# A change to a kernel

A Trainium2 kernel in raw Bass. Each change is traced through the code before it is run; then its result is given, and at the end why.

## The inputs

From the reference program:

~~~python
kernel_name = 'mk_seq_postln_d2_jaxref_r8_d3d2a6'
~~~

The reference program's inputs, by name, type and shape:

~~~text
L0_attn_x: float32 [2, 512, 512]
L0_attn_w_qkv: float32 [512, 768]
L0_attn_w_o: float32 [512, 512]
L0_ffn_bases: int8 [4, 512, 512]
L0_ffn_alphas: float32 [4, 512, 1]
L1_attn_in_proj_w: float32 [18560, 512]
L1_attn_conv_w: float32 [10240, 1, 4]
L1_attn_conv_b: float32 [10240]
L1_attn_dt_bias: float32 [128]
L1_attn_A_log: float32 [128]
L1_attn_D: float32 [128]
L1_attn_norm_w: float32 [8192]
L1_attn_out_w: float32 [512, 8192]
L1_ffn_base_W: float32 [512, 512]
L1_ffn_gate_W: float32 [28, 512]
L1_ffn_lora_A: float32 [28, 8, 512]
L1_ffn_lora_B: float32 [28, 512, 8]
~~~

## The kernel

This version passes the check below. Parts that the changes do not touch are left out, as marked.

~~~python
from contextlib import ExitStack
import numpy as np
import concourse.bass as bass
from concourse import mybir
F32 = mybir.dt.float32
F32R = mybir.dt.float32r
BF16 = mybir.dt.bfloat16
I8 = mybir.dt.int8
U32 = mybir.dt.uint32
ALU = mybir.AluOpType
ACT = mybir.ActivationFunctionType
AX_X = mybir.AxisListType.X
P = 128
SEQS, SEQ, DIM = 2, 512, 512
CHUNKS = SEQS * SEQ // P
CPS = SEQ // P
KT = DIM // P
# ... lines 18 to 24 left out
SSM_HEADS, HEAD_P, STATE, GROUPS, TAPS = 128, 64, 128, 8, 4
INNER = SSM_HEADS * HEAD_P
UNIT_HEADS = SSM_HEADS // GROUPS // 2
# ... lines 28 to 30 left out
STEPS = 2 * CHUNKS
# ... lines 32 to 39 left out
    def sb(self, name, shape, dt=F32, side=None):
        return self.ctx.enter_context(self.nc.sbuf_tensor(name, shape, dt, side=side))
    def ps(self, name, shape, dt=F32):
        return self.ctx.enter_context(self.nc.psum_tensor(name, shape, dt))
    def sem(self, name):
        return self.ctx.enter_context(self.nc.semaphore(name))
def wait(eng, sem, value):
    if not (isinstance(value, int) and value <= 0):
        eng.wait_ge(sem, value)
# ... lines 49 to 52 left out
def over(ap, n):
    p, a = ap.shape
    return ap.unsqueeze(2).to_broadcast([p, a, n])
# ... lines 56 to 64 left out
def attention(nc, d, keep):
    with ExitStack() as ctx:
# ... lines 67 to 116 left out
        k_done, exp_done, pv_done = n.sem("key_scores"), n.sem("exp_done"), n.sem("pv_done")
# ... lines 118 to 154 left out
        with nc.Block() as block:
# ... lines 156 to 170 left out
            def _(pe):
# ... lines 172 to 191 left out
                def flip_q(b, par, j):
                    for c in range(CPS):
                        src = qs[:, par, c, 2 * j:2 * j + 2].rearrange("p h n -> p (h n)")
                        last = pe.transpose(pF[0:ROWS, b, c * P:(c + 1) * P], src.bitcast(F32), ident[:])
                    last.then_inc(f_done, 1)
                def flip_k(b, par):
                    for c in range(CPS):
                        src = ks[:, par, c].rearrange("p u n -> p (u n)")
                        last = pe.transpose(pF[0:ROWS, b, c * P:(c + 1) * P], src.bitcast(F32), ident[:])
                    last.then_inc(f_done, 1)
                def flip_max(b):
                    for c in range(CPS):
                        src = mx[:, c].rearrange("p j n -> p (j n)")[:, 0:68]
# ... lines 205 to 289 left out
            def _(act):
                def empty_projection(c):
                    act.wait_ge(proj_done, c + 1)
                    src = (pF if c < CPS else pKO)[:, 2 * (c % 2):2 * (c % 2) + 2].rearrange("p a n -> p (a n)")
# ... lines 294 to 335 left out
            def _(dve):
# ... lines 337 to 369 left out
                def columns(it):
                    dve.wait_ge(*out_of(it, AHEAD[-1]))
                    at = mx[:, :, :, 0:4].rearrange("p c j (h two) -> p (c j) h two", two=2)
                    src = top[:].rearrange("p c (j h) -> p (c j) h", h=2)
# ... lines 374 to 407 left out
            def _(pool):
# ... lines 409 to 435 left out
                def rotate(it, par):
                    if isinstance(it, int):
                        src = qkv[:, it]
                    else:
                        src = qkv[:, bass.ds(it, 1)].rearrange("p a c n -> p (a c) n")
# ... lines 441 to 483 left out
        self.first = [("x", j, 0) for j in range(UT)] + [("bc", 0, 0), ("bc", 0, 1), ("bc", 1, 0)]
# ... lines 485 to 515 left out
            return sems["cb"], g * CHUNKS + event[1] + 1
# ... lines 517 to 533 left out
class Front:
# ... lines 535 to 545 left out
        self.cumB = n.sb("cum_all", [P, UNIT_HEADS, P])
        self.tab = n.sb("tables_in", [P, 2, 3, CHUNKS, 2 * UNIT_HEADS])
# ... lines 548 to 551 left out
        self.in_staged, self.in_cum, self.in_tables = n.sem("in_staged"), n.sem("in_cum"), n.sem("in_tables")
# ... lines 553 to 569 left out
        first = (g + ahead) * 2 * UNIT_HEADS
# ... lines 571 to 582 left out
    def exps(self, sp, exp_rows, dst, sem, g, k):
# ... lines 584 to 604 left out
    def activate(self, act, event, index, par):
        kind, j, b = event
        act.wait_ge(self.taps, (TAPS - 1) * (index + 1))
        if kind == "x":
            dst, src = tile_of(self.X, b, j), self.conv[:, par].rearrange("p (q t) -> p q t", t=P)
        else:
            dst, src = self.BC[:, j, b * SEQ:(b + 1) * SEQ], self.conv[:, par]
# ... lines 612 to 637 left out
class Ahead:
    def __init__(self, nc, n, front):
# ... lines 640 to 658 left out
        self.stats_done, self.var_done, self.rstd_done = n.sem("stats4"), n.sem("var4"), n.sem("rstd4")
# ... lines 660 to 665 left out
    def load_lora(self, sp, w):
        for i, (lo, hi) in enumerate(self.HALVES):
            sp.dma_start(self.lora[0:hi - lo, i], w[lo:hi, :]).then_inc(self.in_b4, 16)
    def high_part(self, act, k):
        act.wait_ge(self.in_w4[k], 16)
        act.activation(self.high[k], self.raw[k], ACT.Copy).then_inc(self.w4_high, 1)
    def low_part(self, pool, k, gate_done):
# ... lines 673 to 675 left out
        pool.tensor_tensor(self.low[k], self.raw[k], self.high[k].bitcast(F32), ALU.subtract).then_inc(self.w4_low, 1)
    def moments(self, dve, i, src):
        dve.bn_stats(self.stats[:, i % 2], src).then_inc(self.stats_done, 1)
        dve.wait_ge(self.stats_done, 2 * i + 1)
        dve.bn_aggr(self.mv[:, i], self.stats[:, i % 2]).then_inc(self.stats_done, 1)
        dve.wait_ge(self.stats_done, 2 * i + 2)
        dve.tensor_scalar(self.mv[:, i, 1:2], self.mv[:, i, 1:2], EPS, None, ALU.add).then_inc(self.var_done, 1)
# ... lines 683 to 685 left out
    def norm(self, dve, i, dst, sem):
        dve.wait_ge(self.rstd_done, i + 1)
        dve.tensor_scalar(dst, dst, self.mv[:, i, 0:1], self.rstd[:, i:i + 1], ALU.subtract, ALU.mult).then_inc(sem, 1)
def layer0_tail(nc, d, keep):
    with ExitStack() as ctx:
# ... lines 691 to 702 left out
        head_small = n.sb("head_small", [P, 4])
# ... lines 704 to 708 left out
            aT = n1.sb("srcT", [P, 2, 2, KT, P], F32R)
        dt = n.sb("dt", [P, SEQS * SEQ])
# ... lines 711 to 718 stand in the diff
        in_dt, in_head = n.sem("in_dt"), n.sem("in_head")
        const2 = n.sem("const2")
        flipped, flip_out, mm_done, sum_done = n.sem("flipped"), n.sem("flip_out"), n.sem("mm_done"), n.sem("sum_done")
        stats_done, var_done, rstd_done, norm_done = n.sem("stats_done"), n.sem("var_done"), n.sem("rstd_done"), n.sem("norm2_done")
        high2, w_dt_high, w_dt_low = n.sem("src_high"), n.sem("w_dt_high_done"), n.sem("w_dt_low_done")
        w_lin_high, w_lin_low = n.sem("w_lin_high"), n.sem("w_lin_low")
        dt_done, soft, scan = n.sem("dt_done"), n.sem("softplus_steps"), n.sem("decay_steps")
# ... lines 726 to 728 left out
        def source(stage, c, k):
            if stage == 0:
                b, cc = divmod(c, CPS)
# ... lines 732 to 734 left out
        with nc.Block() as block:
            @block.sync
            def _(sp):
                sp.dma_start(w_dt[:], d["w_dt"]).then_inc(in_dt, 16)
                sp.dma_start(head_small[:, 0:2], d["head_small"]).then_inc(in_head, 16)
# ... lines 740 to 750 left out
                for u in range(2 * GROUPS):
                    sp.dma_start(keep["cum_dram"][u].rearrange("c h t -> h c t"),
                                 cum[u * UNIT_HEADS:(u + 1) * UNIT_HEADS, :].rearrange("h (c t) -> h c t", c=CHUNKS)
                                 ).then_inc(to_dram, 16)
                for i in (0, 1):
                    sp.wait_ge(th_out, (i + 1) * CHUNKS)
                    sp.dma_start(keep["table_dram"][:, i], tables[:, i]).then_inc(to_dram, 16)
                sp.dma_start(keep["last_dram"], tables[P - 1:P, 0]).then_inc(to_dram, 16)
# ... lines 759 to 767 left out
            def _(pe):
                fills = 0
                def flip(stage, c):
# ... lines 771 to 773 left out
                    wait(pe, flip_out, fills - 1)
                    for k in range(KT):
                        last = pe.transpose(pT[:, fills % 2, k * P:(k + 1) * P], source(stage, c, k), ident[:])
                    last.then_inc(flipped, 1)
                    fills += 1
                def product(stage, c):
                    i = stage * CHUNKS + c
                    pe.wait_ge(flip_out, i + 1)
# ... lines 782 to 794 left out
                def channels(lo, hi):
                    for i in range(lo, hi):
                        wait(pe, front.taps, (TAPS - 1) * (i - 1))
                        front.project(pe, PLAN.first[i], i % 2, 0, 0)
                pe.wait_ge(flip_out, 3 * CHUNKS)
# ... lines 800 to 802 left out
                for b in range(SEQS):
                    cols = slice(b * SEQ, (b + 1) * SEQ)
                    split_product(pe, pD[:, b], [lambda k, w=w: w[:, k] for w in (dt_high, dt_low)],
                                  [lambda k, x=x: x[:, k, cols] for x in (x_high, x_low)], KT).then_inc(dt_done, 1)
                channels(2, BEFORE_TABLES)
# ... lines 808 to 817 stand in the diff
            def _(act):
                for i in range(3 * CHUNKS):
                    if 2 <= i < 2 + KT:
                        act.activation(w_parts[1][0][:, i - 2], wq_t[:, i - 2], ACT.Copy).then_inc(w_lin_high, 1)
                    if i == CHUNKS:
                        act.wait_ge(in_dt, 16)
                        act.activation(dt_high[:], w_dt[:], ACT.Copy).then_inc(w_dt_high, 1)
                    act.wait_ge(flipped, i + 1)
                    src = pT[:, i % 2].rearrange("p (k t) -> p k t", k=KT)
# ... lines 827 to 832 left out
                    act.activation(dst, src, ACT.Copy).then_inc(high2, 1)
# ... lines 834 to 845 left out
                act.activation(dt[:], both, ACT.Identity, bias=head_small[:, 0:1]).then_inc(soft, 1)
                act.wait_ge(soft, 1)
                act.activation(dabs[:], dt[:], ACT.Abs).then_inc(soft, 1)
                act.wait_ge(soft, 2)
                act.activation(dabs[:], dabs[:], ACT.Exp, scale=-1.0).then_inc(soft, 1)
# ... lines 851 to 865 stand in the diff
                for i in range(BEFORE_TABLES, len(PLAN.first) + 1):
                    channel(i)
            @block.vector
# ... lines 869 to 875 stand in the diff
                    dve.wait_ge(mm_done, i + 1)
                    wait(dve, norm_done, i - CHUNKS + 1)
                    dve.tensor_tensor(dst[:, c], pM[:, i % 2], res[:, c], ALU.add).then_inc(sum_done, 1)
                    dve.wait_ge(sum_done, i + 1)
                    dve.bn_stats(stats[:, i % 2], dst[:, c]).then_inc(stats_done, 1)
                    dve.wait_ge(stats_done, 2 * i + 1)
                    dve.bn_aggr(mv[:, i], stats[:, i % 2]).then_inc(stats_done, 1)
                    dve.wait_ge(stats_done, 2 * i + 2)
                    dve.tensor_scalar(ve[:, i:i + 1], mv[:, i, 1:2], EPS, None, ALU.add).then_inc(var_done, 1)
                def norm(i):
                    stage, c = divmod(i, CHUNKS)
                    dst = x0 if stage == 0 else acc
                    dve.wait_ge(rstd_done, i + 1)
                    dve.tensor_scalar(dst[:, c], dst[:, c], mv[:, i, 0:1], rstd[:, i:i + 1],
                                      ALU.subtract, ALU.mult).then_inc(norm_done, 1)
                def low_part(i):
# ... lines 892 to 898 left out
                    dve.tensor_tensor(low, pT[:, i % 2].rearrange("p (k t) -> p k t", k=KT), high.bitcast(F32),
                                      ALU.subtract).then_inc(flip_out, 1)
                low_part(0)
                for i in range(2 * CHUNKS):
# ... lines 903 to 912 left out
                    elif i == CHUNKS + 1:
                        dve.wait_ge(w_dt_high, 1)
                        dve.tensor_tensor(dt_low[:], w_dt[:], dt_high[:].bitcast(F32), ALU.subtract).then_inc(w_dt_low, 1)
# ... lines 916 to 925 left out
                dve.wait_ge(soft, 5)
                dve.scalar_tensor_tensor(dt[:], dt[:], 0.0, dabs[:], ALU.max, ALU.add).then_inc(scan, 1)
# ... lines 928 to 951 left out
class Experts:
# ... lines 953 to 958 left out
        self.pT, self.pB, self.pS, self.pH = banks
# ... lines 960 to 980 left out
        self.flipped, self.flip_out = n.sem("flipped4"), n.sem("flip_out4")
# ... lines 982 to 1008 left out
        for i, (lo, hi) in enumerate(self.ahead.HALVES):
# ... lines 1010 to 1012 left out
        for i, (lo, hi) in enumerate(self.ahead.HALVES):
# ... lines 1014 to 1041 left out
        for i, (lo, hi) in enumerate(self.ahead.HALVES):
# ... lines 1043 to 1058 left out
    def choose(self, dve, c):
# ... lines 1060 to 1076 left out
        dve.tensor_scalar(self.gates[:, par, 0], self.iota[:], p[:, 0:1], p[:, 5:6], ALU.is_equal, ALU.mult).then_inc(self.pick_steps, 1)
        then(dve.tensor_scalar(self.gates[:, par, 1], self.iota[:], p[:, 1:2], p[:, 6:7], ALU.is_equal, ALU.mult), 9)
        dve.scalar_tensor_tensor(self.gates[:, par, 0], self.gates[:, par, 0], 1.0, self.gates[:, par, 1],
                                 ALU.mult, ALU.add).then_inc(self.gate_sum, 1)
        dve.wait_ge(self.gate_sum, c + 1)
        wait(dve, self.hflip, c - 1)
        dve.scalar_tensor_tensor(self.h[:, par].rearrange("p (e r) -> p e r", r=RANK),
                                 self.side[:, par, EXPERTS:].rearrange("p (e r) -> p e r", r=RANK), LORA_SCALE,
                                 over(self.gates[:, par, 0], RANK), ALU.mult, ALU.mult).then_inc(self.h_done, 1)
    def finish(self, dve, c):
        dve.wait_ge(self.base_done, c + 1)
        dve.tensor_tensor(self.z[:, c], self.pB[:, c % 2], self.x3[:, c], ALU.add).then_inc(self.z_done, 1)
# ... lines 1089 to 1100 left out
def mixer(nc, d, keep, out):
    with ExitStack() as ctx:
# ... lines 1103 to 1105 left out
        X, SG, BC, cumB, tab, skip, p_mix = front.X, front.SG, front.BC, front.cumB, front.tab, front.skip, front.p_mix
# ... lines 1107 to 1109 left out
        cb = n.sb("cb", [P, CHUNKS, P])
        causal = n.sb("causal", [P, P])
        decay = keep["wq_t"][:].rearrange("p k n -> p (k n)").rearrange("p (a h t) -> p a h t", a=2, h=UNIT_HEADS)
# ... lines 1113 to 1119 stand in the diff
        ysq = n.sb("y_squares", [P, UT, P])
        one = n.sb("one_column", [P, 1])
        ssq = n.sb("sum_squares", [P, CHUNKS])
# ... lines 1123 to 1128 left out
        p_gate, p_intra = p_gate_intra[:, 0], p_gate_intra[:, 1]
        p_inter, p_state = p_inter_state[:, 0], p_inter_state[:, 1]
        p_out, p_flip = n.ps("p_out", [P, 512]), n.ps("p_flip", [P, 512])
        in_staged, in_cum, in_tables, in_small = front.in_staged, front.in_cum, front.in_tables, front.in_small
        mix_done, taps, conv_done = front.mix_done, front.taps, front.conv_done
        const3 = n.sem("const3")
# ... lines 1135 to 1146 stand in the diff
        st_done, state_steps, state_done = n.sem("st_done"), n.sem("state_steps"), n.sem("state_done")
        intra_done, y_sum, y_done = n.sem("intra_done"), n.sem("y_sum"), n.sem("y_done")
        sq_done, ms_done, rms_done = n.sem("sq_done"), n.sem("ms_done"), n.sem("rms_done")
        out_done, out_free = n.sem("out_done"), n.sem("out_free")
        out_scaled, acc_done = n.sem("out_scaled"), n.sem("acc_done")
        experts = Experts(nc, n, d, keep, out, (p_inter_state, p_gate_intra, p_mix, p_flip))
# ... lines 1153 to 1161 left out
        def n_feeds(g, k):
            return g * (2 * PER_HALF) + sum(feeds(i % CHUNKS) for i in range(k))
        def n_decays(g, k):
            return g * (2 * SEQS * (CPS - 2)) + sum(feeds(i % CHUNKS) and carries(i % CHUNKS) for i in range(k))
        def step(g, k):
            return g * STEPS + k
# ... lines 1168 to 1174 left out
        with nc.Block() as block:
            @block.sync
            def _(sp):
                def group(g, first, last):
                    for k in range(STEPS):
                        half, c = divmod(k, CHUNKS)
                        s = step(g, k)
                        if k + 1 < STEPS or not last:
                            sp.wait_ge(arg_done, s + 1)
# ... lines 1184 to 1193 left out
                        if k == 2 and not last:
                            sp.wait_ge(exp_done, step(g, 0) + 1)
                            wait(sp, xskip_done, step(g, 0))
# ... lines 1197 to 1228 left out
            def _(pe):
                freed = {"taps": taps, "cb": cb_done}
                def flip_x(g, k):
                    c = k % CHUNKS
                    src = chunk_of(X, c // CPS, c % CPS)
# ... lines 1234 to 1237 left out
                def project_out(g, k):
                    s, half = step(g, k), k // CHUNKS
                    if k % CHUNKS == 0:
                        pe.wait_ge(out_split, (g * 2 + half + 1) * UT)
                    pe.wait_ge(y_split, s + 1)
                    wait(pe, out_free, s)
                    split_product(pe, p_out[:], [lambda j, i=i: yT[:, i, j] for i in range(2)],
                                  [lambda j, i=i: wo[:, i, j] for i in range(2)], UT).then_inc(out_done, 1)
# ... lines 1246 to 1263 left out
                def group(g, first, last):
                    for k in range(STEPS):
# ... lines 1266 to 1269 left out
                        before = None if first and k == 0 else (g if k else g - 1, (k - 1) % STEPS)
# ... lines 1271 to 1281 left out
                        if c == 0:
                            if before:
                                project_gate(s)
                                project_out(*before)
# ... lines 1286 to 1297 left out
                        else:
# ... lines 1299 to 1302 left out
                            if carries(c):
                                pe.wait_ge(state_done, n_feeds(g, k))
                                wait(pe, xskip_done, s)
# ... lines 1306 to 1308 left out
                                                  state[:, 2 * j:2 * j + 2].rearrange("p h e -> p (h e)"),
                                                  BC[:, 1, cols], start=True, stop=True)
# ... lines 1311 to 1318 stand in the diff
                                pe.wait_ge(cb_done, g * CHUNKS + c + 1)
                            wait(pe, state_done, n_feeds(g, k))
                            pe.matmul(p_state[:], Btok[:, c], xs[:].rearrange("p h e -> p (h e)"),
                                      start=True, stop=True).then_inc(st_done, 1)
# ... lines 1323 to 1337 stand in the diff
                groups(pe, group)
                pe.wait_ge(ms_read, GROUPS * STEPS - 1)
                experts.flip(pe, 0)
                pe.wait_ge(state_done, n_feeds(GROUPS, 0))
                experts.flip(pe, 1)
                project_out(GROUPS - 1, STEPS - 1)
                pe.wait_ge(flip_out, GROUPS * STEPS)
                square_sums(GROUPS - 1, STEPS - 1, p_flip)
# ... lines 1346 to 1350 left out
            def _(act):
                def gate_high_part(unit, j):
# ... lines 1353 to 1355 left out
                    act.activation(wg[:, 0, j].rearrange("p k n -> p (k n)"), staged[:, j], ACT.Copy).then_inc(gate_high, 1)
                def out_high_part(unit, half):
                    act.wait_ge(in_staged, unit * 32 + 32)
                    for j in range(UT):
                        at_ = UT * (TAPS + 1) + j
                        act.activation(wo[:, 0, j], staged[:, j], ACT.Copy, scale=small[:, half, at_:at_ + 1]).then_inc(out_high, 1)
                for j in range(UT):
# ... lines 1363 to 1371 stand in the diff
                    wait(act, out_done, s)
                    act.activation(yT[:, 0].rearrange("p j t -> p (j t)"), p_intra, ACT.Copy).then_inc(y_high, 1)
                def square_y(g, k):
                    act.wait_ge(y_split, step(g, k) + 1)
                    wait(act, ms_mm, step(g, k))
                    act.activation(ysq[:].rearrange("p j t -> p (j t)"), p_intra, ACT.Square).then_inc(sq_done, 1)
                def keep_half(g, k):
                    act.wait_ge(out_done, step(g, k) + 1)
                    wait(act, acc_done, (g - 1) * CHUNKS + k + 1)
                    act.activation(half_out[:, k % CHUNKS], p_out[:], ACT.Copy).then_inc(out_free, 1)
                def scale_out(g, c):
                    act.wait_ge(out_free, step(g, CHUNKS + c) + 1)
                    act.wait_ge(rms_done, g * CHUNKS + c + 1)
                    act.activation(half_out[:, c], half_out[:, c], ACT.Copy, scale=rms[:, c:c + 1]).then_inc(out_scaled, 1)
# ... lines 1386 to 1403 stand in the diff
                    phase, j = gate_tile(s)
                    act.wait_ge(gate_done, s + AHEAD + 1)
# ... lines 1406 to 1408 left out
                def channels_of(e, index, par, g, k):
                    if e[0] == "x":
                        act.wait_ge(xskip_done, step(g, k) + 1)
# ... lines 1412 to 1414 left out
                def group(g, first, last):
                    for k in range(STEPS):
                        half, c = divmod(k, CHUNKS)
                        s = step(g, k)
                        before = None if first and k == 0 else (g if k else g - 1, (k - 1) % STEPS)
                        target = 1 - half if c >= CPS else half
                        convs = [(i, e) for i, e in enumerate(PLAN.events(g, k, last)) if e[0][0] != "cb"]
# ... lines 1422 to 1427 left out
                        if c == 0:
                            if before:
                                late = [e for e in PLAN.events(*before, False) if e[0][0] != "cb"]
                                for e, _, index in late:
                                    channels_of(e, index, PLAN.conv_parity(before[1], e), *before)
                                square_y(*before)
# ... lines 1434 to 1466 left out
                        if c == CHUNKS - 1:
# ... lines 1468 to 1472 left out
                            if not (last and half):
                                decay_exps(s + 1, (k + 1) % STEPS, 0, UNIT_HEADS // 2)
                                high_y(g, k)
                                decay_exps(s + 1, (k + 1) % STEPS, UNIT_HEADS // 2)
                            if not half:
                                keep_half(*before)
# ... lines 1479 to 1485 left out
                        if before[1] < CHUNKS:
                            keep_half(*before)
# ... lines 1488 to 1503 left out
            def _(dve):
                dve.memset(neg_half[:], -0.5).then_inc(const3, 1)
                dve.memset(one[:], 1.0).then_inc(const3, 1)
                def out_low_part(unit, half):
                    for j in range(UT):
                        at_ = UT * (TAPS + 1) + j
# ... lines 1510 to 1534 stand in the diff
                    dve.tensor_tensor(yT[:, 1].rearrange("p j t -> p (j t)"), p_intra,
                                      yT[:, 0].rearrange("p j t -> p (j t)").bitcast(F32), ALU.subtract).then_inc(y_split, 1)
                def mean_square(g, k, src=p_inter):
                    half, c = divmod(k, CHUNKS)
                    dve.wait_ge(ms_mm, step(g, k) + 1)
                    if half == 0:
                        dve.tensor_copy(ssq[:, c:c + 1], src[:, 0:1]).then_inc(ms_read, 1)
                        return
                    dve.tensor_scalar(mean_sq[:, c, 0:1], src[:, 0:1], ssq[:, c:c + 1], 1.0 / GROUP_W,
                                      ALU.add, ALU.mult).then_inc(ms_read, 1)
                    dve.wait_ge(ms_read, step(g, k) + 1)
                    dve.tensor_scalar(mean_sq[:, c, 1:2], mean_sq[:, c, 0:1], EPS, None, ALU.add).then_inc(ms_done, 1)
                def out_halves(g, k):
                    c = k % CHUNKS
                    dve.wait_ge(out_done, step(g, k) + 1)
                    dve.tensor_tensor(half_out[:, c], p_out[:], half_out[:, c], ALU.add).then_inc(out_free, 1)
                def out_sum(g, c):
                    dve.wait_ge(out_free, step(g, CHUNKS + c) + 1)
# ... lines 1553 to 1555 left out
                    dve.scalar_tensor_tensor(acc[:, c], half_out[:, c], rms[:, c:c + 1], acc[:, c],
                                             ALU.mult, ALU.add).then_inc(acc_done, 1)
                def skip_part(g, k):
                    half, c = divmod(k, CHUNKS)
                    src = chunk_of(X, c // CPS, c % CPS)
                    for j in range(UT):
                        gain = skip[:, g % 2, half, j:j + 1]
                        if carries(c):
                            m = dve.scalar_tensor_tensor(xskip[:, j], src[:, j], gain, p_inter[:, j * P:(j + 1) * P],
                                                         ALU.mult, ALU.add)
                        else:
                            m = dve.tensor_scalar(xskip[:, j], src[:, j], gain, None, ALU.mult)
                    m.then_inc(xskip_done, 1)
                def make_y(g, k):
                    s, c = step(g, k), k % CHUNKS
                    dve.wait_ge(intra_done, s + 1)
                    dve.wait_ge(xskip_done, s + 1)
                    dve.tensor_tensor(p_intra[:], p_intra[:], xskip[:].rearrange("p j t -> p (j t)"),
                                      ALU.add).then_inc(y_sum, 1)
                    dve.wait_ge(sg_done, (s // CPS + 1) * CPS)
                    dve.wait_ge(y_sum, s + 1)
                    tiles = p_intra.rearrange("p (j t) -> p j t", t=P)
                    dve.tensor_tensor(tiles, tiles, chunk_of(SG, c // CPS, c % CPS), ALU.mult).then_inc(y_done, 1)
# ... lines 1579 to 1584 left out
                def group(g, first, last):
                    for k in range(STEPS):
                        half, c = divmod(k, CHUNKS)
                        s = step(g, k)
                        mine = slice(half * UNIT_HEADS, (half + 1) * UNIT_HEADS)
                        events = PLAN.events(g, k, last)
                        before = None if first and k == 0 else (g if k else g - 1, (k - 1) % STEPS)
                        older = None if first and k < 2 else (g if k > 1 else g - 1, (k - 2) % STEPS)
                        if c == 0 and before:
                            y_low_part(*before)
                        if older:
# ... lines 1596 to 1610 stand in the diff
                            nc_ = n_carries(g, k)
                            dve.wait_ge(inter_done, nc_ + 1)
                            dve.wait_ge(in_exp, (nc_ + 1) * 32)
                            dve.tensor_tensor(p_inter[:], p_inter[:], ecum[:].rearrange("p j t -> p (j t)"),
                                              ALU.mult).then_inc(carried_done, 1)
                            dve.wait_ge(carried_done, nc_ + 1)
                            skip_part(g, k)
                            if feeds(c):
                                if k == 1:
                                    dve.wait_ge(exps_done, g + 1)
                                dve.tensor_tensor(state[:], state[:], over(exps[:, 1, c, mine], HEAD_P),
                                                  ALU.mult).then_inc(state_steps, 1)
# ... lines 1623 to 1633 stand in the diff
                            for i, (e, fill, index) in enumerate(events):
                                if e[0] != "cb":
                                    front.run_taps(dve, e, index, PLAN.parity(k, i), PLAN.conv_parity(k, e),
# ... lines 1637 to 1650 left out
                        if feeds(c):
                            nf = n_feeds(g, k)
                            flat = state[:].rearrange("p h e -> p (h e)")
                            dve.wait_ge(st_done, nf + 1)
                            if carries(c):
                                dve.wait_ge(state_steps, n_decays(g, k) + 1)
                                dve.tensor_tensor(flat, p_state[:], flat, ALU.add).then_inc(state_done, 1)
# ... lines 1658 to 1669 left out
                mean_square(GROUPS - 1, STEPS - 1, p_flip)
# ... lines 1671 to 1680 left out
            def _(pool):
# ... lines 1682 to 1684 left out
                                   pattern=[[1, P]], channel_multiplier=-1).then_inc(const3, 1)
                def gate_low_part(unit, j):
                    pool.wait_ge(gate_high, unit * UT + j + 1)
# ... lines 1688 to 1693 stand in the diff
                    c = k % CHUNKS
                    pool.wait_ge(ms_done, g * CHUNKS + c + 1)
                    pool.tensor_tensor(rms[:, c:c + 1], mean_sq[:, c, 1:2], neg_half[:], ALU.pow).then_inc(rms_done, 1)
                def add_out(g, c):
                    at_ = g * CHUNKS + c
                    pool.wait_ge(out_scaled, at_ + 1)
                    pool.tensor_tensor(acc[:, c], acc[:, c], half_out[:, c], ALU.add).then_inc(acc_done, 1)
                def sum_squares(s):
                    pool.wait_ge(sq_done, s + 1)
                    pool.tensor_tensor(ysq[:, 0:2], ysq[:, 0:2], ysq[:, 2:4], ALU.add).then_inc(sq_sum, 1)
                    pool.wait_ge(sq_sum, s * 2 + 1)
                    pool.tensor_tensor(ysq[:, 0], ysq[:, 0], ysq[:, 1], ALU.add).then_inc(sq_sum, 1)
                def group(g, first, last):
                    for k in range(STEPS):
                        half, c = divmod(k, CHUNKS)
# ... lines 1709 to 1737 stand in the diff
                            add_out(g, c - 3)
                        if k in (1, 2, 3) and not first:
# ... lines 1740 to 1752 left out
                inverse_rms(GROUPS - 1, STEPS - 2)
                sum_squares(GROUPS * STEPS - 1)
                inverse_rms(GROUPS - 1, STEPS - 1)
# ... lines 1756 to 1760 left out
def build(nc, d, out):
    cum_rows = nc.dram_tensor("cum_rows", [GROUPS, 2, CHUNKS, UNIT_HEADS * P], F32, kind="Internal").ap()
    exp_rows = nc.dram_tensor("exp_rows", [GROUPS, 2, CHUNKS, UNIT_HEADS * P], F32, kind="Internal").ap()
# ... lines 1764 to 1840 left out
~~~

## The check

Each version is built for the chip and then run in the instruction-level simulator with its race detector on. The run must end, and the outputs must be finite and agree with the reference within bounds. A version can fail by a data race, a semaphore race, a deadlock, NaN or inf, wrong values, a read of memory that it has not written, or a refusal by the build. The simulator fills memory that was never written with NaN and refuses most reads of bytes that still belong to an earlier tile. The race detector takes semaphore waits and drains, with what follows from them, as order. Queue order serves between TensorE's matmuls and transposes, except in the row-tile case below; on another engine it does not order a compute instruction's write after an earlier compute instruction's read, whatever the distance. It also counts as data races, when nothing orders them, two engines on one PSUM bank and 32-partition quadrant, reads included; two matmuls from different row tiles of one tiling mode into one bank and quadrant; and two Pool instructions in which different Q7 cores both read or both write the same 16 partitions, the cores being counted from each operand's start partition. A wait on an engine's compute instruction covers its earlier compute instructions. Most reads of SBUF or PSUM bytes last written under another tensor's name are refused, padding included.

## Change 1, to the kernel above

~~~diff
--- before.py
+++ after.py
@@ -711,8 +711,7 @@
         dabs = n.sb("dt_abs", [P, SEQS * SEQ])
         cum = n.sb("cum", [P, SEQS * SEQ])
         tables = n.sb("tables", [P, 2, CHUNKS, SSM_HEADS])
-        cumT, log_dtT = tables[:, 0], tables[:, 1]
-        log_dt = dt
+        cumT, dtT = tables[:, 0], tables[:, 1]
         pT = n.ps("pT2", [P, 2, 512])
         pM = n.ps("pM2", [P, 2, 512])
         pD = n.ps("pD2", [P, 2, 512])
@@ -808,10 +807,8 @@
                 pe.wait_ge(scan, CHUNKS + 1)
                 for i in range(2 * CHUNKS):
                     c = i % CHUNKS
-                    if i == CHUNKS:
-                        pe.wait_ge(soft, 6)
                     wait(pe, th_out, i - 1)
-                    src = (cum if i < CHUNKS else log_dt)[:, c * P:(c + 1) * P]
+                    src = (cum if i < CHUNKS else dt)[:, c * P:(c + 1) * P]
                     pe.transpose(pT[:, i % 2, 0:P], src, ident[:]).then_inc(th_done, 1)
                 channels(BEFORE_TABLES, len(PLAN.first))
             @block.scalar
@@ -851,15 +848,12 @@
                 act.wait_ge(soft, 3)
                 act.activation(head_small[:, 2:3], head_small[:, 1:2], ACT.Exp).then_inc(soft, 1)
                 act.activation(dabs[:], dabs[:], ACT.Ln, bias=1.0).then_inc(soft, 1)
-                act.wait_ge(const2, 3)
-                act.wait_ge(stats_done, 4 * CHUNKS + 1)
-                act.activation(log_dt[:], dt[:], ACT.Ln, bias=head_small[:, 3:4]).then_inc(soft, 1)
                 front.activate(act, PLAN.first[0], 0, 0)
                 for i in range(2, BEFORE_TABLES):
                     channel(i)
                 for i in range(2 * CHUNKS):
                     act.wait_ge(th_done, i + 1)
-                    act.activation((cumT if i < CHUNKS else log_dtT)[:, i % CHUNKS], pT[:, i % 2, 0:P],
+                    act.activation((cumT if i < CHUNKS else dtT)[:, i % CHUNKS], pT[:, i % 2, 0:P],
                                    ACT.Copy).then_inc(th_out, 1)
                 act.wait_ge(scan, CHUNKS + 1)
                 act.activation(dabs[:], cum[:], ACT.Exp).then_inc(exp_rows_done, 1)
@@ -869,7 +863,6 @@
             def _(dve):
                 dve.memset(neg_half[:], -0.5).then_inc(const2, 1)
                 dve.memset(ones[:], 1.0).then_inc(const2, 1)
-                dve.memset(head_small[:, 3:4], 1e-30).then_inc(const2, 1)
                 def residual(i):
                     stage, c = divmod(i, CHUNKS)
                     dst, res = x0 if stage == 0 else acc, x0
@@ -1113,7 +1106,10 @@
         logs = n.sb("end_logs", [P, CHUNKS, 2 * UNIT_HEADS])
         exps = n.sb("group_exps", [P, 2, CHUNKS, 2 * UNIT_HEADS])
         state = n.sb("state", [P, UNIT_HEADS, HEAD_P])
-        xtok = n.sb("x_tokens", [P, 2, UNIT_HEADS, HEAD_P])
+        neg = n.sb("minus_cum", [P, 2, CHUNKS, 2 * UNIT_HEADS])
+        dtend = n.sb("group_dt_end", [P, CHUNKS, 2 * UNIT_HEADS])
+        xtok = n.sb("x_tokens", [P, UNIT_HEADS, HEAD_P])
+        xdt = n.sb("x_dt", [P, UNIT_HEADS, HEAD_P])
         xs = n.sb("x_to_state", [P, UNIT_HEADS, HEAD_P])
         xskip = n.sb("x_skip", [P, UT, P])
         ecum = n.sb("exp_cum", [P, UT, P])
@@ -1135,12 +1131,12 @@
         gate_high, gate_split = n.sem("gate_high"), n.sem("gate_split")
         out_high, out_split = n.sem("out_high"), n.sem("out_split")
         y_high = n.sem("y_high")
-        logs_done, exps_done = n.sem("end_logs_done"), n.sem("exps_done")
+        logs_done, exps_done, dtend_done = n.sem("end_logs_done"), n.sem("exps_done"), n.sem("dt_end_done")
         arg_done, exp_done, decay_done = n.sem("arg_done"), n.sem("decay_exp_done"), n.sem("decay_done")
         flip_done, flip_out = n.sem("flip_done"), n.sem("flip_emptied")
         in_exp, y_split = n.sem("in_exp"), n.sem("y_split")
         sq_sum, ms_mm, ms_read = n.sem("squares_summed"), n.sem("ms_product"), n.sem("ms_read")
-        xs_done, xskip_done = n.sem("xs_done"), n.sem("xskip_done")
+        xs_done, xdt_done, xskip_done = n.sem("xs_done"), n.sem("xdt_done"), n.sem("xskip_done")
         gate_done, sg_done = n.sem("gate_done"), n.sem("sg_done")
         cb_done = n.sem("cb_done")
         inter_done, carried_done = n.sem("inter_done"), n.sem("carried_done")
@@ -1311,8 +1307,7 @@
                                 m.then_inc(inter_done, 1)
                             for i, e in convs:
                                 conv_event(i, e)
-                            if c < CHUNKS - 1:
-                                project_out(*before)
+                            project_out(*before)
                         if feeds(c):
                             pe.wait_ge(xs_done, n_feeds(g, k) + 1)
                             if half == 0:
@@ -1323,15 +1318,13 @@
                         if (k + 1) % CPS:
                             flip_x(g, k + 1)
                         pe.wait_ge(decay_done, s + 1)
-                        pe.wait_ge(flip_out, s + 1)
+                        pe.wait_ge(xdt_done, s + 1)
                         wait(pe, sq_done, s)
                         for h in range(UNIT_HEADS):
                             j, a = divmod(h, 2)
-                            m = pe.matmul(p_intra[a * HEAD_P:(a + 1) * HEAD_P, j * P:(j + 1) * P], xtok[:, k % 2, h],
+                            m = pe.matmul(p_intra[a * HEAD_P:(a + 1) * HEAD_P, j * P:(j + 1) * P], xdt[:, h],
                                           decay[:, k % 2, h], start=True, stop=True)
                         m.then_inc(intra_done, 1)
-                        if c == CHUNKS - 1:
-                            project_out(*before)
                         if before:
                             wait(pe, xskip_done, s + 1)
                             square_sums(*before, p_inter)
@@ -1363,9 +1356,8 @@
                     gate_high_part(0, j)
                 def empty_x(g, k):
                     act.wait_ge(flip_done, step(g, k) + 1)
-                    wait(act, intra_done, step(g, k) - 1)
-                    wait(act, xs_done, n_feeds(g, k - 1) if k else n_feeds(g - 1, STEPS - 1))
-                    act.activation(xtok[:, k % 2].rearrange("p h e -> p (h e)"), p_flip[:], ACT.Copy).then_inc(flip_out, 1)
+                    wait(act, xdt_done, step(g, k))
+                    act.activation(xtok[:].rearrange("p h e -> p (h e)"), p_flip[:], ACT.Copy).then_inc(flip_out, 1)
                 def high_y(g, k):
                     s = step(g, k)
                     act.wait_ge(y_done, s + 1)
@@ -1386,18 +1378,19 @@
                 def group_exps(g):
                     act.wait_ge(logs_done, 2 * g + 2)
                     wait(act, state_steps, n_decays(g, 0))
-                    wait(act, xs_done, n_feeds(g, 0))
+                    wait(act, dtend_done, g)
                     act.activation(exps[:, 0].rearrange("p c h -> p (c h)"),
                                    logs[:].rearrange("p c h -> p (c h)"), ACT.Exp)
                     act.activation(exps[:, 1].rearrange("p c h -> p (c h)"),
                                    tab[:, g % 2, 2].rearrange("p c h -> p (c h)"), ACT.Exp).then_inc(exps_done, 1)
                 def decay_exps(s, k, lo=0, hi=UNIT_HEADS):
                     half, c = divmod(k, CHUNKS)
-                    act.wait_ge(arg_done, s + 1)
+                    if lo == 0:
+                        act.wait_ge(arg_done, s + 1)
                     for h in range(lo, hi):
                         head = half * UNIT_HEADS + h
                         m = act.activation(decay[:, k % 2, h], decay[:, k % 2, h], ACT.Exp,
-                                           bias=tab[:, s // STEPS % 2, 1, c, head:head + 1])
+                                           bias=neg[:, s // STEPS % 2, c, head:head + 1])
                     if hi == UNIT_HEADS:
                         m.then_inc(exp_done, 1)
                 def silu_gate(s):
@@ -1510,25 +1503,12 @@
                         dve.wait_ge(out_high, unit * UT + j + 1)
                         dve.scalar_tensor_tensor(wo[:, 1, j], staged[:, j], small[:, half, at_:at_ + 1],
                                                  wo[:, 0, j].bitcast(F32), ALU.mult, ALU.subtract).then_inc(out_split, 1)
-                def end_logs(g):
-                    dve.wait_ge(in_tables, g * 80 + 80)
-                    wait(dve, exps_done, g)
-                    dve.tensor_tensor(logs[:], tab[:, g % 2, 2], tab[:, g % 2, 0], ALU.subtract).then_inc(logs_done, 1)
-                    dve.wait_ge(logs_done, 2 * g + 1)
-                    dve.tensor_tensor(logs[:], logs[:], tab[:, g % 2, 1], ALU.add).then_inc(logs_done, 1)
-                def arguments(s, k):
-                    half, c = divmod(k, CHUNKS)
-                    dve.wait_ge(in_cum, s * 16 + 16)
-                    if k == 0:
-                        dve.wait_ge(in_tables, s // STEPS * 80 + 80)
-                    wait(dve, intra_done, s - 1)
-                    for h in range(UNIT_HEADS):
-                        head = half * UNIT_HEADS + h
-                        own = tab[:, s // STEPS % 2, 0, c, head:head + 1]
-                        m = dve.tensor_scalar(decay[:, k % 2, h], cumB[:, h], own, own, ALU.min, ALU.subtract)
-                    m.then_inc(arg_done, 1)
-                end_logs(0)
-                arguments(0, 0)
+                def decayed(g, k):
+                    c = k % CHUNKS
+                    dve.wait_ge(exp_done, step(g, k) + 1)
+                    dve.wait_ge(cb_done, g * CHUNKS + (c + 1 if k < CHUNKS else CHUNKS))
+                    dve.tensor_tensor(decay[:, k % 2], decay[:, k % 2], cb[:, c].unsqueeze(1).to_broadcast([P, UNIT_HEADS, P]),
+                                      ALU.mult).then_inc(decay_done, 1)
                 dve.wait_ge(const3, 4)
                 def y_low_part(g, k):
                     dve.wait_ge(y_high, step(g, k) + 1)
@@ -1596,15 +1576,11 @@
                             mean_square(*older)
                         if older and older[1] >= CHUNKS:
                             out_halves(*older)
-                        if c > 1 and not (last and k == STEPS - 1):
-                            arguments(s + 1, (k + 1) % STEPS)
                         if half == 0:
                             bank = PLAN.parity(k, 0)
                             dve.wait_ge(mix_done, events[0][1] + 1)
                             dve.tensor_copy(Btok[:, c], p_mix[:, bank, 0:P])
                             dve.tensor_tensor(cb[:, c], p_mix[:, bank, P:2 * P], causal[:], ALU.mult).then_inc(cb_done, 1)
-                        if c < 2:
-                            arguments(s + 1, k + 1)
                         if c and before:
                             y_low_part(*before)
                         if carries(c):
@@ -1623,11 +1599,12 @@
                         else:
                             dve.wait_ge(conv_done, len(PLAN.first) if first and k == 0 else
                                         PLAN.ready(g, k - 1, ("x", UT - 1, c // CPS)))
+                            if not s:
+                                dve.wait_ge(in_tables, 80)
                             skip_part(g, k)
                         if last and half and c > 1:
                             out_sum(g, c - 2)
-                        if k == STEPS - 1 and not last:
-                            end_logs(g + 1)
+                        decayed(g, k)
                         if half and c in (1, 2) and not last:
                             front.bc_high_part(dve, g * 5 + 6, c - 1)
                         def taps_of(events):
@@ -1688,6 +1665,24 @@
                     pool.tensor_tensor(wg[:, 1, j].rearrange("p k n -> p (k n)"), staged[:, j],
                                        wg[:, 0, j].rearrange("p k n -> p (k n)").bitcast(F32),
                                        ALU.subtract).then_inc(gate_split, 1)
+                def end_logs(g):
+                    pool.wait_ge(in_tables, g * 80 + 80)
+                    wait(pool, exps_done, g)
+                    pool.tensor_tensor(logs[:], tab[:, g % 2, 2], tab[:, g % 2, 0], ALU.subtract).then_inc(logs_done, 1)
+                    pool.tensor_scalar(neg[:, g % 2], tab[:, g % 2, 0], -1.0, None, ALU.mult).then_inc(logs_done, 1)
+                def arguments(s, k):
+                    half, c = divmod(k, CHUNKS)
+                    mine = slice(half * UNIT_HEADS, (half + 1) * UNIT_HEADS)
+                    pool.wait_ge(in_cum, s * 16 + 16)
+                    wait(pool, intra_done, s - 1)
+                    pool.tensor_tensor(decay[:, k % 2], cumB[:], over(tab[:, s // STEPS % 2, 0, c, mine], P),
+                                       ALU.min).then_inc(arg_done, 1)
+                def dt_end(g):
+                    pool.wait_ge(exps_done, g + 1)
+                    pool.tensor_tensor(dtend[:], tab[:, g % 2, 1], exps[:, 0], ALU.mult).then_inc(dtend_done, 1)
+                    pool.wait_ge(dtend_done, g + 1)
+                end_logs(0)
+                arguments(0, 0)
                 for j in range(UT):
                     gate_low_part(0, j)
                 def inverse_rms(g, k):
@@ -1709,29 +1704,27 @@
                         s = step(g, k)
                         mine = slice(half * UNIT_HEADS, (half + 1) * UNIT_HEADS)
                         before = (g if k else g - 1, (k - 1) % STEPS)
-                        if k == 0:
-                            pool.wait_ge(exps_done, g + 1)
                         older = (g if k > 1 else g - 1, (k - 2) % STEPS)
                         def to_state():
                             wait(pool, st_done, n_feeds(g, k))
-                            pool.tensor_tensor(xs[:], xtok[:, k % 2], over(exps[:, 0, c, mine], HEAD_P),
+                            pool.tensor_tensor(xs[:], xtok[:], over(dtend[:, c, mine], HEAD_P),
                                                ALU.mult).then_inc(xs_done, 1)
-                        def decayed():
-                            if not (first and k < 2) and older[1] >= CHUNKS:
-                                inverse_rms(*older)
-                            pool.wait_ge(exp_done, s + 1)
-                            if half == 0:
-                                pool.wait_ge(cb_done, g * CHUNKS + c + 1)
-                            pool.tensor_tensor(decay[:, k % 2], decay[:, k % 2],
-                                               cb[:, c].unsqueeze(1).to_broadcast([P, UNIT_HEADS, P]),
-                                               ALU.mult).then_inc(decay_done, 1)
-                        if c % CPS == 0:
-                            decayed()
+                        def to_scores():
+                            wait(pool, intra_done, s)
+                            pool.tensor_tensor(xdt[:], xtok[:], over(tab[:, g % 2, 1, c, mine], HEAD_P),
+                                               ALU.mult).then_inc(xdt_done, 1)
+                        if k == 0:
+                            dt_end(g)
+                        pool.wait_ge(flip_out, s + 1)
                         if feeds(c):
-                            pool.wait_ge(flip_out, s + 1)
                             to_state()
-                        if c % CPS:
-                            decayed()
+                        to_scores()
+                        if not (last and k == STEPS - 1):
+                            arguments(s + 1, (k + 1) % STEPS)
+                        if not (first and k < 2) and older[1] >= CHUNKS:
+                            inverse_rms(*older)
+                        if k == STEPS - 2 and not last:
+                            end_logs(g + 1)
                         if not (first and k == 0):
                             sum_squares(s - 1)
                         if half and c > 2 and not last:
~~~

### Trace

1. Diff in order.
 - layer0_tail: `log_dt` goes and table 1 holds plain `dt`.
 - PE drops `soft` 6. ACT drops its waits on const2 3 and stats_done 33, and the Ln. DVE drops the third const2 memset.
 - mixer: `neg` [P,2,8,16], `dtend` [P,8,16] and `xdt` [P,8,64] are new; `xtok` loses its two slots. Semaphores dtend_done and xdt_done are new.
 - PE: `project_out` at c=7 moves ahead of the intra matmuls, whose operand becomes `xdt`.
 - ACT: `empty_x` waits xdt_done, `group_exps` waits dtend_done, and the exp bias is `neg`.
 - DVE: `end_logs` and `arguments` leave, `decayed` arrives, and in_tables is waited only at s=0.
 - Pool: gains `end_logs`, `arguments`, `dt_end` and `to_scores`; loses `decayed`.

2. Softplus. The soft increments are Identity 1, Abs 2, Exp 3, head Exp 4, Ln 5, and DVE's `wait_ge(soft, 5)` is still met. DVE then writes `dt` with scan 1. PE transposes after scan CHUNKS+1 = 9, which covers that write. The removed ACT waits protected an in-place overwrite of `dt`, and no one overwrites it now. const2 falls from three memsets to two; the only printed wait for 3 is removed, and other const2 waits are left out. Column 3 of `head_small` has no printed reader.

3. Algebra. Old weight: exp(min(cumB,own) - own + log dt). New weight: exp(min(cumB,own) + neg) with neg = -own, and `xdt` carries dt. Both cum and dt go by source token, which is the partition in tab and in `xtok`. The state input was exp(last - cum + log dt); it is now dt times exp(last - cum) in `dtend`. No factor is lost or counted twice. The 1e-30 guard goes with the logarithm.

4. Shapes and space. UNIT_HEADS = 8. `over(tab[..., mine], P)` gives [P,8,128], matching cumB. `over(dtend[:, c, mine], 64)` matches `xtok`. `tab[:, g % 2, 1]`, `exps[:, 0]` and `dtend` are all [P,8,16]. All Pool operands are SBUF, so the Pool ban on PSUM is respected. Growth is 1024 + 512 + 2048 - 2048 = 1536 bytes per partition. The whole sum cannot be formed.

5. `decay` ownership. Pool `arguments(s,k)` writes slot k%2 after `wait(pool, intra_done, s - 1)`. For s=2 that is 1, the end of step 0, slot 0's last reader. ACT waits arg_done s+1, DVE waits exp_done s+1, PE waits decay_done s+1. Does `decay_exps` with lo=4 need its own wait? Its lo=0 call comes earlier on ACT and waited for the single write of all eight heads. Ordered at every handover.

6. `cb` now read and written on DVE. The read at (g,8+c) precedes the write at (g+1,c), and queue order does not settle write after read. decay_done leads to PE, intra_done and `make_y`'s `wait_ge(intra_done, s + 1)` in the same step. The write is therefore behind a wait. `decayed` also waits cb_done c+1, or 8 in half 1, before reading.

7. xtok/xdt/xs. `empty_x` at s waits xdt_done s, the read at s-1; `to_state` precedes `to_scores` on Pool, so that wait covers both readers. `to_scores` waits intra_done s before rewriting `xdt`: step 0 none, step 1 needs 1, step 127 needs 127. PE waits xdt_done s+1. The removed PE flip_out wait follows from xdt_done, because Pool waited flip_out s+1.

8. `dtend`. Could `dt_end(g)` overwrite what `to_state(g-1,14)` still reads, both on Pool? `end_logs(g)` is issued at k=14 after that read; ACT waits logs_done 2g+2, then raises exps_done g+1, for which `dt_end` waits. That chain covers the read. The fresh write is waited with dtend_done g+1 before use. The `exps` rewrite waits dtend_done g and state_steps.

9. `neg` and `logs`. `end_logs(g+1)` at k=14 waits in_tables and exps_done g+1, so the old `logs` are consumed. `arguments` for (g+1,0) comes at k=15, after it on Pool, so ACT's arg_done wait also covers `neg`. `neg` of group g-1 had its last ACT read before exp_done, decay_done and intra_done of that group, which Pool has waited past.

10. `skip` for g>=1: DVE no longer waits in_tables there. Before `skip_part(g,0)` DVE runs `y_low_part(g-1,15)`, waiting y_high. On ACT `decay_exps(s+1, ..., 0, 4)` precedes `high_y`, and it waited arg_done of (g,0), which follows Pool's `in_tables` wait for g. The chain delivers the load. At s=0 the new `wait_ge(in_tables, 80)` serves.

11. Table reload. SP at k=2 waits exp_done step(g,0)+1. That implies `arguments` of (g,0), later on Pool than `to_scores(g-1,15)`, the last reader of table 1 in the slot being refilled. cumB reload waits arg_done s+1, now Pool's reader. Both reloads follow their reads.

12. PE at c=7. `project_out(6)` waits y_split 7 and out_free 6. y_split 7 comes from DVE at step 7, before `skip_part`; out_free 6 is `keep_half(5)` in ACT step 6. Neither needs intra of step 7. At k=15 out_free 14 comes from `out_halves(13)`, early in DVE step 15. `high_y(7)` wants out_done 7, which arrives sooner now. No cycle in the printed lines.

13. Pool progress. At step s it needs flip_out s+1, st_done of earlier feeds and intra_done s, then in_cum for s+1, which SP issues after arg_done s+1. Might ACT ask for arg_done s+2 or rms_done before `empty_x(s)` at c=0 or 4, where flip_x is not issued a step ahead? That ACT order stands in left-out lines. At c=7 the printed order has x of step 7 flipped a step earlier, so `arguments` can proceed. `inverse_rms` and `sum_squares` come after `arguments` and feed only later work as printed.

14. Forecast: every moved read has a covering chain. The riskiest new access is `skip_part(g,0)` without its own table wait, closed by `dve.wait_ge(y_high, step(g, k) + 1)` through ACT's arg_done. The remaining doubt is a cycle through the unseen ACT order at c=0 and c=4. A pass is expected.

Verdict before the run: it passes the check (chance of passing: 77 in 100).

### Result

The version was refused by the build.

~~~text
AssertionError: tensor_tensor on nc.gpsimd: min with in0 dt.float32, in1 dt.float32 and out dt.float32 has no Pool-engine datapath: with a floating-point out the Pool engine runs only pow, or add, subtract and mult on floating-point inputs (neuron-cc: NCC_IBIR766 "the Pool engine only supports pow/add/subtract/mult for float TensorTensor", or NCC_IXCG966 / NCC_IXCG083 when in0 is a 32- or 64-bit integer); use nc.vector.tensor_tensor
  line 1782, in build: mixer(nc, d, keep, out)
  line 1657, in mixer: @block.gpsimd
  line 1685, in _: arguments(0, 0)
  line 1678, in arguments: pool.tensor_tensor(decay[:, k % 2], cumB[:], over(tab[:, s // STEPS % 2, 0, c, mine], P),
~~~

## Trying a fix

The message refuses a GpSimd `tensor_tensor` whose operation is `min`, with both inputs and the output in float32. The failing call is the first `arguments(0, 0)`. Change 1 moved `arguments` from DVE to Pool and replaced eight per-head `tensor_scalar` calls by one `tensor_tensor` over `cumB` and the broadcast `own`, using `ALU.min`. Float `tensor_tensor` on Pool allows only pow, add, subtract and mult. The repair must keep the clamp, since `exp` runs before the causal product, and keep one `arg_done` increment; coming from Pool, that increment also covers `neg` for ACT. Per-head `pool.tensor_scalar` with the [P, 1] column does both; a move to DVE would lose that cover. The other printed Pool `tensor_tensor` calls use add, subtract, mult or pow.

~~~diff
--- before.py
+++ after.py
@@ -1673,9 +1673,11 @@
                 def arguments(s, k):
                     half, c = divmod(k, CHUNKS)
-                    mine = slice(half * UNIT_HEADS, (half + 1) * UNIT_HEADS)
                     pool.wait_ge(in_cum, s * 16 + 16)
                     wait(pool, intra_done, s - 1)
-                    pool.tensor_tensor(decay[:, k % 2], cumB[:], over(tab[:, s // STEPS % 2, 0, c, mine], P),
-                                       ALU.min).then_inc(arg_done, 1)
+                    for h in range(UNIT_HEADS):
+                        head = half * UNIT_HEADS + h
+                        own = tab[:, s // STEPS % 2, 0, c, head:head + 1]
+                        m = pool.tensor_scalar(decay[:, k % 2, h], cumB[:, h], own, None, ALU.min)
+                    m.then_inc(arg_done, 1)
                 def dt_end(g):
                     pool.wait_ge(exps_done, g + 1)
~~~

The refused form is gone: each head takes its minimum against a per-partition scalar, and the eighth instruction raises `arg_done` once, covering the other seven. Counts, space and values stay as the change meant them. The new risk is that the build also refuses `min` in a Pool `tensor_scalar`, on which the message is silent. Beyond that, the ACT order in left-out lines may hide a deadlock. A pass is somewhat more likely than not. Chance of passing: 70 in 100.

The patched version passed the check.

The run confirms that `min` is accepted in a Pool `tensor_scalar` and that the rest of change 1 passes, though not on a chip. The patch cures the fault for the check. It gives up the single call for eight heads and nothing else. A move to DVE would lose the `arg_done` cover, though `act.wait_ge(logs_done, 2 * g + 2)` covers `neg` too, if the left-out order puts `group_exps` first. It would also take Pool out of the `arg_done` chains on which steps 10 and 11 rest, so those would have to be traced again.

## Why change 1 failed

The deciding rule comes from the message and concerns the instruction form: a float `tensor_tensor` on Pool has a short list of operations, and `min` is outside it. Before the change the minimum was part of `dve.tensor_scalar` on the Vector engine, and the Pool product in `decayed` was an `ALU.mult`, so no Pool `tensor_tensor` broke the rule. No count or semaphore enters into it.

On a chip. The build refuses this version, so no program exists and nothing reaches a chip.

The trace in hindsight. Step 4 fell short. It says "All Pool operands are SBUF, so the Pool ban on PSUM is respected", and so tests shapes and memory but never the operation. Step 5 then takes "Pool `arguments(s,k)` writes slot k%2" as a running instruction, and steps 9, 10, 11 and 13 build on it. Those orderings follow from the printed waits and hold for the patched version too, which keeps `arguments` on Pool with the same waits and increment. Step 14 repeats the omission: it names a cycle as the remaining doubt, with the Pool operation still unchecked.

The printed code gave a cue. Every other printed Pool `tensor_tensor` uses `ALU.subtract`, `ALU.pow`, `ALU.add` or `ALU.mult`. The single `ALU.min` comes from a removed line that called `dve.tensor_scalar` and carried `ALU.min, ALU.subtract`. Listing the Pool operations one by one would have singled it out, though the rule itself had to be known. The doubt left open in step 13, a cycle at c = 0 and c = 4, did not come true: the patched version ran to its end.

To carry over. For any float `tensor_tensor` on Pool, whether new, moved from the Vector engine or made from a `tensor_scalar` on the way, check its ALU operation as well as its memory and shape: by the message, only pow, add, subtract and mult are accepted, and min is refused.
